# A change to a kernel

A Trainium2 kernel in raw Bass. Each change is traced through the code before it is run; then its result is given, and at the end why.

## The inputs

From the reference program:

~~~python
kernel_name = 'mk_decoder_postln_d1_seqx_r4_21fa3b'
~~~

The reference program's inputs, by name, type and shape:

~~~text
x: float32 [4, 512, 256]
ctx_1024: float32 [4, 1024, 256]
L0_attn_ln_gamma: float32 [256]
L0_attn_ln_beta: float32 [256]
L0_attn_q_gamma: float32 [64]
L0_attn_k_gamma: float32 [64]
L0_attn_w_q: float32 [256, 256]
L0_attn_w_k: float32 [256, 256]
L0_attn_w_v: float32 [256, 256]
L0_attn_w_o: float32 [256, 256]
L0_attn_b_o: float32 [256]
L0_xattn_cos: float32 [1024, 32]
L0_xattn_sin: float32 [1024, 32]
L0_xattn_ln_lat_g: float32 [256]
L0_xattn_ln_lat_b: float32 [256]
L0_xattn_ln_ctx_g: float32 [256]
L0_xattn_ln_ctx_b: float32 [256]
L0_xattn_Wq: float32 [256, 1024]
L0_xattn_Wkv: float32 [256, 2048]
L0_xattn_Wo: float32 [1024, 256]
L0_xattn_bo: float32 [256]
L0_ffn_g1: float32 [256]
L0_ffn_Wq: float32 [256, 256]
L0_ffn_Wdkv: float32 [256, 128]
L0_ffn_Wuk: float32 [128, 256]
L0_ffn_Wuv: float32 [128, 256]
L0_ffn_Wo: float32 [256, 256]
L0_ffn_g2: float32 [256]
L0_ffn_gate_w: float32 [256, 8]
L0_ffn_w1: float32 [8, 256, 512]
L0_ffn_w2: float32 [8, 512, 256]
~~~

## The kernel

This version passes the check below. Parts that the changes do not touch are left out, as marked.

~~~python
from contextlib import ExitStack
import numpy as np
import concourse.bass as bass
from concourse import mybir
ALU = mybir.AluOpType
ACT = mybir.ActivationFunctionType
AX = mybir.AxisListType
F32 = mybir.dt.float32
F32R = mybir.dt.float32r
I32 = mybir.dt.int32
BF16 = mybir.dt.bfloat16
P = 128
B, S, D = 4, 512, 256
KD = D // P
TB = S // P
NT = B * TB
UP = 16
RSQRT_MAGIC = 0x5F3759DF
def as32(ap):
    return ap.bitcast(F32)
class Chain:
    def __init__(self, eng, sem):
        self.eng, self.sem, self.n, self.base = eng, sem, 0, 0
    def start(self, base):
        self.n, self.base = 0, base
    def step(self, ins):
        self.n += 1
        ins.then_inc(self.sem, 1)
        self.eng.wait_ge(self.sem, UP + self.base + self.n)
# ... lines 30 to 37 left out
class Semaphores:
    def __init__(self, nc, ctx, names):
        self.of = {n: ctx.enter_context(nc.semaphore(n)) for n in names}
# ... lines 41 to 43 left out
class Scope:
    def __init__(self, nc, ctx, tag, sems):
        self.nc, self.ctx, self.tag, self.sems = nc, ctx, tag, sems
    def sb(self, name, shape, dt=F32):
        return self.ctx.enter_context(self.nc.sbuf_tensor(f"{self.tag}_{name}", shape, dt))
    def ps(self, name, shape, dt=F32):
        return self.ctx.enter_context(self.nc.psum_tensor(f"{self.tag}_{name}", shape, dt))
    def sem(self, name):
        return self.sems.of[f"{self.tag}_{name}"]
    def dma_sem(self, name):
        return self.ctx.enter_context(self.nc.semaphore(f"{self.tag}_{name}"))
def tile_of(x, t, n=1):
    return x[:, bass.ds(t, n), :]
def flat(ap):
    return ap.rearrange("p a n -> p (a n)")
# ... lines 59 to 61 left out
        last = nc.vector.bn_stats(st[:, i, :], x)
# ... lines 63 to 65 left out
        last = nc.vector.bn_aggr(mv[:, i, :], st[:, i, :])
    ch.step(last)
def layer_norm_stats(nc, ch, tiles, st, mv, rstd, tmp, eps):
    row_stats(nc, ch, tiles, st, mv, tmp)
    ch.step(nc.vector.tensor_scalar_add(mv[:, 0:len(tiles), 1], mv[:, 0:len(tiles), 1], eps))
    newton_rsqrt(nc, ch, rstd[:, 0:len(tiles)], mv[:, 0:len(tiles), 1], tmp[:, 0:len(tiles)], None)
LN_STEPS = 3 + RSQRT_STEPS
class Fills:
    def __init__(self, items, by_act):
        self.items = items
        self.no = {f: n for n, f in enumerate(items)}
        self.act = [sum(map(by_act, items[:n])) for n in range(len(items) + 1)]
        self.dve = [n - a for n, a in enumerate(self.act)]
        self.count = len(items)
        assert self.count % 2 == 0
AH, AD = 4, 64
# ... lines 82 to 89 stand in the diff
        w_lo = sc.sb("w_lo", [P, KD, 3 * D], F32R)
        wo = sc.sb("wo", [P, KD, D])
        g_in = sc.sb("g_in", [P, KD])
        b_in = sc.sb("b_in", [P, KD])
        gam = sc.sb("gam", [P, AG, AD])
        bo = sc.sb("bo", [P, D])
        st = sc.sb("st", [P, NT, 6])
        mv = sc.sb("mv", [P, NT, 2])
        rstd = sc.sb("rstd", [P, NT])
        tmp = sc.sb("tmp", [P, TB * AG])
# ... lines 100 to 107 left out
        v_next = sc.sb("v_next", [P, TB, D])
# ... lines 109 to 115 left out
        w_st = prob[:, 0:3, :].rearrange("p a n -> p (a n)").rearrange("p (k n) -> p k n", k=KD)
        pT = sc.sb("pT", [P, 2, TB, S])
        oT = sc.sb("oT", [P, KD, S])
        p_tp = sc.ps("p_tp", [P, 2, S])
        p_s = sc.ps("p_s", [P, 3, S])
# ... lines 121 to 128 stand in the diff
        qkv_full, qkv_free = sc.sem("qkv_full"), sc.sem("qkv_free")
        stacked = sc.sem("stacked")
        s_full, max_ready, exp_ready, norm_ready = (sc.sem(n) for n in ("s_full", "max_ready", "exp_ready", "norm_ready"))
        av_done, o_free = sc.sem("av_done"), sc.sem("o_free")
        y_full, y_added, v_ready = sc.sem("y_full"), sc.sem("y_added"), sc.sem("v_ready")
        N_ST = 3 * AH
        UN = AH * TB
# ... lines 136 to 141 left out
        first = Fills([f for u in sorted(next_fills) for f in next_fills[u]], by_act)
# ... lines 143 to 150 left out
        def _(sp):
            sp.dma_start(X[:, 0:NT, :], x_dram.rearrange("b (i p) d -> p (b i) d", p=P)).then_inc(x_loaded, 16)
            for n, w in enumerate((wqT, wkT, wvT)):
                sp.dma_start(w_st[:, :, n * D:(n + 1) * D], w.rearrange("(k p) n -> p k n", p=P)).then_inc(loaded, 16)
            sp.dma_start(wo[:, :, :], woT.rearrange("(k p) n -> p k n", p=P)).then_inc(loaded, 16)
            with nc.allow_non_contiguous_dma("small vectors"):
                sp.dma_start(g_in[:, :], ln_g.rearrange("(k p) -> p k", p=P)).then_inc(loaded, 16)
                sp.dma_start(b_in[:, :], ln_b.rearrange("(k p) -> p k", p=P)).then_inc(loaded, 16)
            for h in range(AG):
# ... lines 160 to 172 stand in the diff
                plan, _, act0, dve0 = c
                n = plan.no[f]
                pe.wait_ge(tp_free_act, UP + act0 + plan.act[max(n - 1, 0)])
                pe.wait_ge(tp_free_dve, UP + dve0 + plan.dve[max(n - 1, 0)])
                return p_tp[:, n % 2, :]
            def emptied(c, f):
                plan, _, act0, dve0 = c
                n = plan.no[f]
                pe.wait_ge(tp_free_act, UP + act0 + plan.act[n + 1])
                pe.wait_ge(tp_free_dve, UP + dve0 + plan.dve[n + 1])
# ... lines 183 to 209 left out
            def attention(b, more):
# ... lines 211 to 245 left out
                for i in range(TB):
                    bank = (p_s[:, 2, :], p_o)[i // 2]
                    cols = slice((i % 2) * D, (i % 2 + 1) * D)
                    for k in range(KD):
                        last = nc.tensor.matmul(bank[:, cols], oT[:, k, i * P:(i + 1) * P], wo[:, k, :], start=(k == 0), stop=(k == KD - 1))
# ... lines 251 to 259 stand in the diff
                turn(START, f, 0)
            emptied(START, ("ST", N_ST - 1))
            with pe.Fori(0, B - 1) as b:
                attention(b, True)
            attention(B - 1, False)
        @block.scalar
        def _(act):
            def out_of_bank(c, f, b):
# ... lines 268 to 275 left out
                elif f[0] == "ST":
                    act.wait_ge(s_full, UP + b * UN)
                    ins = nc.scalar.activation(stT[:, f[1], :], bank, ACT.Copy)
                else:
                    act.wait_ge(av_done, UP + b * AH + f[1] - 1)
                    ins = nc.scalar.activation(pT[:, f[1] % 2, f[2], :], bank, ACT.Copy)
                ins.then_inc(tp_free_act, 1)
            def qkv_out(i, b):
                act.wait_ge(qkv_full, UP + b * TB + i + 1)
                if i == 0:
                    act.wait_ge(stacked, UP + b)
                    act.wait_ge(v_ready, UP + b)
# ... lines 288 to 293 stand in the diff
                    act.wait_ge(av_done, UP + b * AH + 2 * k + 2)
                    act.wait_ge(y_full, UP + b * TB)
                    nc.scalar.activation(oT[:, k, :], p_o[:, :], ACT.Copy).then_inc(o_free, 1)
                for u in range(UN + 3):
                    if u < UN:
                        act.wait_ge(max_ready, UP + b * UN + u + 1)
                        act.wait_ge(av_done, UP + b * AH + u // TB - 2)
# ... lines 301 to 304 left out
                    if more:
                        for f in next_fills.get(u, []):
                            out_of_bank(c, f, b + 1)
                        if QKV_AT <= u < QKV_AT + TB:
                            qkv_out(u - QKV_AT, b + 1)
# ... lines 310 to 320 stand in the diff
                attention(b, True)
            attention(B - 1, False)
        @block.vector
        def _(dve):
            ch = Chain(dve, dve_steps)
            def out_of_bank(c, f, b):
# ... lines 327 to 330 left out
                dve.wait_ge(tp_full, UP + fills0 + n + 1)
# ... lines 332 to 381 left out
            def add_bias(t0, t1):
                ch.step(nc.vector.tensor_tensor(X[:, t0:t1, :], X[:, t0:t1, :], bo[:, :].unsqueeze(1).broadcast_to([P, t1 - t0, D]), ALU.add))
            def out_stats(t0, t1):
                layer_norm_stats(nc, ch, [X[:, t, :] for t in range(t0, t1)], st, mv, rstd, tmp, 1e-5)
            def out_norm(t0, t1):
                for t in range(t0, t1):
                    last = nc.vector.tensor_scalar(X[:, t, :], X[:, t, :], mv[:, t - t0, 0:1], rstd[:, t - t0:t - t0 + 1], ALU.subtract, ALU.mult)
                ch.step(last)
            def attention(b, more):
                c = counts(b, more)
                DONE = NT - TB
# ... lines 393 to 396 left out
                for u in range(UN + 3):
# ... lines 398 to 425 left out
                    else:
                        if u == 2:
                            add_bias(0, DONE)
                        if u == 4:
                            out_stats(0, DONE)
                        if u == 7:
                            out_norm(0, DONE)
                for i in range(TB):
                    dve.wait_ge(y_full, UP + b * TB + i // 2 * 2 + 2)
                    xi = flat(tile_of(X, b * TB + i))
                    bank = (p_s[:, 2, :], p_o)[i // 2]
# ... lines 437 to 456 stand in the diff
            stack_high()
            stack_low()
# ... lines 459 to 465 stand in the diff
                assert ch.n == loop_steps, (ch.n, loop_steps)
            ch.start(first_steps + (B - 1) * loop_steps)
            attention(B - 1, False)
            add_bias(NT - TB, NT)
            out_stats(NT - TB, NT)
            out_norm(NT - TB, NT)
XH, XD = 16, 64
XP = XH // 2
SC = 1024
CT = SC // P
# ... lines 476 to 492 stand in the diff
        bo = sc.sb("bo", [P, D])
# ... lines 494 to 500 stand in the diff
        rstd = sc.sb("rstd", [P, NL])
        tmp = sc.sb("tmp", [P, NL])
# ... lines 503 to 506 left out
        kv = sc.sb("kv", [P, 2, CT, 2 * P])
        t1 = sc.sb("t1", [P, 4, 2, XD])
        t2 = sc.sb("t2", [P, 4, 2, XD])
        stk = sc.sb("stk", [P, 2, CT, 2, P])
        kT = sc.sb("kT", [P, 2, SC], F32R)
        qT = sc.sb("qT", [P, 2, 2, S], F32R)
        ex = sc.sb("ex", [P, 4, 2, S])
        acc = sc.sb("acc", [P, 2, S])
# ... lines 515 to 528 stand in the diff
        p_bg = sc.ps("p_bg", [P, 2, S])
        m = {n: sc.sem(n) for n in XA_SEMS} | {n: sc.dma_sem(n) for n in XA_DMA_SEMS}
# ... lines 531 to 534 left out
        for p in range(XP):
# ... lines 536 to 545 left out
        NU = XP * PC
        LAST = NU - PC
# ... lines 548 to 555 left out
        no = {f: i for i, f in enumerate(order)}
        act_by = [sum(map(by_act, order[:i + 1])) for i in range(NF)]
        dve_by = [sum(map(by_dve, order[:i + 1])) for i in range(NF)]
        NA, NV = act_by[-1], dve_by[-1]
        assert NF % 2 == 0
# ... lines 561 to 573 stand in the diff
                    sp.dma_start(b_in[:, n, :], bb.rearrange("(k p) -> p k", p=P)).then_inc(m["c_loaded"], 16)
# ... lines 575 to 583 stand in the diff
                    for j in range(2):
                        sp.dma_start(as32(wqd[:, h % 2, :, j * XD:(j + 1) * XD]),
                                     as32(wq[:, :, :, h * XD:(h + 1) * XD].rearrange("p a k n -> p (a k) n"))).then_inc(wqd_loaded[h % 2], 16)
                    if prefetch and h == 2:
                        sp.wait_ge(m["cx_used"], UP + b + 1)
                        sp.dma_start(cx[:, :, :], ctx_dram[bass.ds(b + 1, 1), :, :].rearrange("b (t p) d -> p (b t) d", p=P))\
                            .then_inc(m["cx_loaded"], 16)
# ... lines 591 to 597 stand in the diff
            ROPES = 2 * XP
            with pool.Fori(0, B) as b:
                for r in range(ROPES):
                    p, q = divmod(r, 2)
                    pool.wait_ge(m["rot_ready"], UP + b * ROPES + r + 1)
                    nc.gpsimd.tensor_tensor(t1[:, :, :, 0:32], t1[:, :, :, 0:32], t2[:, :, :, 32:64], ALU.add)
                    nc.gpsimd.tensor_tensor(t1[:, :, :, 32:64], t1[:, :, :, 32:64], t2[:, :, :, 0:32], ALU.add).then_inc(m["kr_ready"], 1)
# ... lines 605 to 607 left out
                    nc.gpsimd.tensor_tensor(stk[:, p % 2, t, :, XD:P], t1[:, :, :, :], stk[:, p % 2, t, :, 0:XD], ALU.subtract)\
                        .then_inc(m["stk_ready"], 1)
        ROPES = 2 * XP
# ... lines 611 to 617 stand in the diff
                pe.wait_ge(m["bg_dve"], UP + b * NV + (dve_by[n - 2] if n >= 2 else dve_by[NF + n - 2] - NV))
                return p_bg[:, n % 2, :]
            def product(out, x, w, halves):
                steps = [(x[i], w[j], k) for i, j in halves for k in range(KD)]
                for n, (xx, ww, k) in enumerate(steps):
                    last = nc.tensor.matmul(out, xx(k), ww(k), start=(n == 0), stop=(n == len(steps) - 1))
                return last
            def background(f, b):
                out = fill(f, b)
                if f == ("T", 0):
                    pe.wait_ge(m["normed"], UP + b + 1)
# ... lines 629 to 715 left out
            with pe.Fori(0, B - 1) as b:
                batch(b, True)
            batch(B - 1, False)
# ... lines 719 to 726 stand in the diff
                n = no[f]
                act.wait_ge(m["bg_full"], UP + b * NF + n + 1)
                src = p_bg[:, n % 2, :]
                if f[0] == "T":
                    i = f[1]
                    if i < 4:
                        k, t = divmod(4 * i, CT)
# ... lines 734 to 796 left out
            with act.Fori(0, B - 1) as b:
                batch(b, True)
            batch(B - 1, False)
# ... lines 800 to 815 stand in the diff
                    return
                n = no[f]
                dve.wait_ge(m["bg_full"], UP + b * NF + n + 1)
# ... lines 819 to 832 left out
            def rotate(r, b):
# ... lines 834 to 839 left out
                nc.vector.tensor_tensor(t2[:, :, :, :], k4, s2[:, t, :].unsqueeze(2).broadcast_to([P, 4, 2, XD]), ALU.mult)\
                    .then_inc(m["rot_ready"], 1)
            def recip(k, j, b):
                cols = slice(j * (S // 2), (j + 1) * (S // 2))
                dve.wait_ge(m["sum_full"], UP + b * XH + 2 * k + 2)
                dve.wait_ge(m["oT_ready"], UP + b * XP + k)
                nc.vector.reciprocal(rcp[:, cols], p_sum[:, cols]).then_inc(m["sum_used"], 1)
            def divide(k, b):
                dve.wait_ge(m["sum_used"], UP + b * 2 * XP + 2 * k + 2)
                dve.wait_ge(m["o_out"], UP + b * XP + k + 1)
# ... lines 850 to 859 stand in the diff
            def stats_done():
                n = CT + TB
                nc.vector.memset(tmp[:, 0:1], 0.0)
                for i in range(n):
                    last = nc.vector.bn_aggr(mv[:, i, :], st[:, i, :])
                ch.step(last)
                ch.step(nc.vector.tensor_scalar_add(mv[:, 0:n, 1], mv[:, 0:n, 1], 1e-5))
# ... lines 867 to 873 left out
            def split_high(b):
                dve.wait_ge(m["bg_act"], UP + b * NA + act_by[5])
                dve.wait_ge(m["bg_dve"], UP + b * NV + dve_by[5])
                dve.wait_ge(m["bg_full"], UP + b * NF + 6)
                nc.vector.tensor_copy(lT_hi[:, :, :], lT).then_inc(m["cx_used"], 1)
                ch.step(nc.vector.tensor_copy(cT_hi[:, :, :], cT))
            def split_low():
# ... lines 881 to 887 stand in the diff
                        dve.wait_ge(m["exp_ready"], UP + b * NU + u + 1)
                        e = ex[:, u % 4, :, :]
                        nc.vector.tensor_scalar(e, e, LO, HI, ALU.max, ALU.min).then_inc(m["clipped"], 1)
                        dve.wait_ge(m["clipped"], UP + b * NU + u + 1)
                        if c >= 1:
                            base = b * 3 * XH + 3 * h
                            if c == 1:
                                dve.wait_ge(m["esum_ready"], UP + b * XH + h)
                                first = ex[:, (u - 1) % 4, :, :]
                            else:
                                dve.wait_ge(m["added"], UP + base + c - 1)
                                first = acc[:, :, :]
# ... lines 900 to 913 left out
                    if more:
# ... lines 915 to 920 left out
                        if u == LAST + 1:
                            dve.wait_ge(m["bg_full"], UP + (b + 1) * NF)
                            normalise(range(CT, CT + TB), b + 1).then_inc(m["normed"], 1)
                        for f in next_fills.get(u, []):
                            evacuate(f, b + 1)
                        if u == LAST + 4:
# ... lines 927 to 932 stand in the diff
                if more:
                    rotate(0, b + 1)
                    rotate(1, b + 1)
                    for f in first_fills[11:13]:
                        evacuate(f, b + 1)
                for i, x in enumerate(latents(b)):
# ... lines 939 to 971 stand in the diff
LG = LH // 4
MASKED = -1e30
KEPT = TB * (TB + 1) // 2 * P
FIRST = [i * (i + 1) // 2 * P for i in range(TB)]
# ... lines 976 to 982 stand in the diff
def latent_attention(nc, sems, X, ident, x2_dram, g_dram, w_q, w_dkv, w_uk, w_uv, w_o):
    with ExitStack() as ctx:
        sc = Scope(nc, ctx, "la", sems)
        w_hi = sc.sb("w_hi", [P, KD, D + LAT], F32R)
        w_lo = sc.sb("w_lo", [P, KD, D + LAT], F32R)
        u_hi = sc.sb("u_hi", [P, 2 * D], F32R)
        u_lo = sc.sb("u_lo", [P, 2 * D], F32R)
        wo = sc.sb("wo", [P, LG, D])
        g_in = sc.sb("g_in", [P, KD])
        st = sc.sb("st", [P, TB, 6])
        mv = sc.sb("mv", [P, TB, 2])
        rstd = sc.sb("rstd", [P, TB])
        tmp = sc.sb("tmp", [P, TB])
# ... lines 996 to 1000 left out
        ch_ = sc.sb("ch", [P, S], F32R)
# ... lines 1002 to 1015 left out
        w_st = flat(pT0[:, 0, :, :])[:, 0:KD * (D + LAT)].rearrange("p (k n) -> p k n", k=KD)
        u_st = pT0[:, 1, 0, :]
        pT = [pT0[:, :, :, :], big[:, 0:4 * 3 * S].rearrange("p (h t n) -> p h t n", h=4, t=3)]
        oT = sc.sb("oT", [P, LG, S])
# ... lines 1020 to 1024 left out
        m = {n: sc.sem(n) for n in LA_SEMS} | {n: sc.dma_sem(n) for n in LA_DMA_SEMS}
        T2, T3 = KD, KD + 2 * LP
        FILLS = T3 + 3 * LH
        HALF = FILLS // 2
        assert FILLS % 2 == 0
# ... lines 1030 to 1035 stand in the diff
        def _(sp):
            sp.dma_start(w_st[:, :, 0:D], w_q.rearrange("(k p) n -> p k n", p=P)).then_inc(m["loaded"], 16)
            sp.dma_start(w_st[:, :, D:D + LAT], w_dkv.rearrange("(k p) n -> p k n", p=P)).then_inc(m["loaded"], 16)
            sp.dma_start(u_st[:, 0:D], w_uk).then_inc(m["loaded"], 16)
            sp.dma_start(u_st[:, D:2 * D], w_uv).then_inc(m["loaded"], 16)
# ... lines 1041 to 1055 stand in the diff
            pool.wait_ge(m["pool_steps"], UP + 5)
            nc.gpsimd.affine_select(out=mask_b[:, :], in_=mask_b[:, :], compare_op=ALU.is_ge, fill=MASKED, base=0,
                                    pattern=[[-1, P]], channel_multiplier=1).then_inc(m["pool_steps"], 1)
            nc.gpsimd.affine_select(out=ident_b[:, :], in_=ident_b[:, :], compare_op=ALU.not_equal, fill=1.0, base=0,
                                    pattern=[[-1, P]], channel_multiplier=1).then_inc(m["pool_steps"], 1)
            with pool.Fori(0, B) as b:
                for h in range(LH):
                    pool.wait_ge(m["exp_ready"], UP + b * 3 * LH + 3 * h + 3)
                    pool.wait_ge(m["inverted"], UP + b * LH + h + 1)
                    pr = prob[:, h % NB_P, FIRST[TB - 1]:KEPT]
# ... lines 1066 to 1074 stand in the diff
                    return p_tp[:, n % 2, :]
                def emptied(n):
                    pe.wait_ge(m["tp_free_act"], UP + b * HALF + (n + 1) // 2)
                    pe.wait_ge(m["tp_free_dve"], UP + b * HALF + n // 2)
                pe.wait_ge(m["xn_ready"], UP + b + 1)
                for kk in range(KD):
                    bank = fill(kk)
                    for i in range(TB):
# ... lines 1083 to 1088 stand in the diff
                last.then_inc(m["c_full"], 1)
                for i in range(TB):
                    for n, (x, w, kk) in enumerate(steps):
# ... lines 1092 to 1095 left out
                for i in range(TB):
                    if i >= 2:
                        pe.wait_ge(m["qkv_free"], UP + b * (TB + 2) + i + 1)
                    for n, (x, w) in enumerate(((ch_, u_hi), (ch_, u_lo), (cl_, u_hi))):
# ... lines 1100 to 1105 stand in the diff
                    for i in range(TB):
                        last = nc.tensor.transpose(bank[:, i * P:(i + 1) * P], src[:, i, a % LP, :], ident[:, :])
                    last.then_inc(m["tp_full"], 1)
# ... lines 1109 to 1129 left out
                def values(g, j):
# ... lines 1131 to 1138 left out
                    if j == TB - 1:
                        last.then_inc(m["av_done"], 1)
# ... lines 1141 to 1146 left out
                    if s >= LAG + 4:
                        values((s - LAG) // 4 - 1, (s - LAG) % 4)
                for j in range(TB):
# ... lines 1150 to 1155 stand in the diff
                                                start=(g == 0), stop=(g == LG - 1))
# ... lines 1157 to 1163 stand in the diff
                nc.scalar.activation(xT[:, 0, :], p_tp[:, 0, :], ACT.Identity, scale=g_in[:, 0:1]).then_inc(m["tp_free_act"], 1)
                act.wait_ge(m["c_full"], UP + b + 1)
                nc.scalar.activation(cT[:, :], p_o[:, :], ACT.Copy).then_inc(m["o_free"], 1)
                act.wait_ge(m["qkv_full"], UP + b * (TB + 1) + 1)
                for n in range(2):
                    nc.scalar.activation(q[:, n:TB:2, :], p_s[:, n, :].rearrange("p (a d) -> p a d", a=2), ACT.Copy, scale=LD ** -0.5)\
                        .then_inc(m["qkv_free"], 1)
# ... lines 1171 to 1193 left out
                for s in range(LH + LAG):
# ... lines 1195 to 1206 left out
                    if s >= LAG + 8 and (s - LAG) % 4 == 0:
                        g = (s - LAG) // 4 - 2
                        act.wait_ge(m["av_done"], UP + b * LG + g + 1)
                        nc.scalar.activation(oT[:, g, :], p_o[:, :], ACT.Copy).then_inc(m["o_free"], 1)
                for g in range(LG - 2, LG):
                    act.wait_ge(m["av_done"], UP + b * LG + g + 1)
                    nc.scalar.activation(oT[:, g, :], p_o[:, :], ACT.Copy).then_inc(m["o_free"], 1)
# ... lines 1214 to 1227 stand in the diff
                ch.step(nc.vector.scalar_tensor_tensor(mv[:, :, 1], mv[:, :, 1], 1e-6, tmp[:, :], ALU.add, ALU.add))
                newton_rsqrt(nc, ch, rstd[:, :], mv[:, :, 1], tmp[:, :], None)
                for i in range(TB):
                    last = nc.vector.tensor_scalar(xn[:, i, :], xs[i], rstd[:, i:i + 1], None, ALU.mult)
                last.then_inc(m["xn_ready"], 1)
                dve.wait_ge(m["tp_full"], UP + b * FILLS + 2)
                nc.vector.tensor_scalar(xT[:, 1, :], p_tp[:, 1, :], g_in[:, 1:2], None, ALU.mult).then_inc(m["tp_free_dve"], 1)
                dve.wait_ge(m["tp_free_act"], UP + b * HALF + 1)
                dve.wait_ge(m["tp_free_dve"], UP + b * HALF + 1)
                ch.step(nc.vector.tensor_copy(xh[:, :, :], xT[:, :, :]))
                nc.vector.tensor_tensor(xl[:, :, :], xT[:, :, :], as32(xh[:, :, :]), ALU.subtract).then_inc(m["xs_ready"], 1)
# ... lines 1239 to 1285 left out
                        nc.vector.tensor_copy(pT[h // 4 % 2][:, h % 4, n, c0:S], p_tp[:, 1, c0:S]).then_inc(m["tp_free_dve"], 1)
# ... lines 1287 to 1304 left out
NE, EH = 8, 512
EC = EH // P
NB = NT // TB
ME_SEMS = ("dve_steps", "iota_ready", "xn_ready", "tp_full", "tp_free", "ts_ready", "lg_full", "diff_ready",
# ... lines 1309 to 1311 left out
def experts(nc, sems, X, ident, x2_dram, g_dram, gate_w, w1, w2, comb_dram, out):
    with ExitStack() as ctx:
        sc = Scope(nc, ctx, "me", sems)
# ... lines 1315 to 1317 left out
        st = sc.sb("st", [P, NT, 6])
        mv = sc.sb("mv", [P, NT, 2])
        rstd = sc.sb("rstd", [P, NT])
        tmp = sc.sb("tmp", [P, NT])
# ... lines 1322 to 1332 left out
        w_st = sc.sb("w_st", [P, 2, KD * EH])
        w_hi = sc.sb("w_hi", [P, 2, 2, KD * EH], F32R)
        w_lo = sc.sb("w_lo", [P, 2, 2, KD * EH], F32R)
# ... lines 1336 to 1345 left out
        w_loaded = m["w_loaded"]
        cb_loaded = [sc.dma_sem(f"cb_loaded{i}") for i in range(2)]
        NC = NB * EC
# ... lines 1349 to 1445 left out
        def _(dve):
# ... lines 1447 to 1490 left out
            STEPS = 2 + 4 * NC
            with dve.Fori(0, NE // 2) as ep:
# ... lines 1493 to 1498 left out
                    nc.vector.tensor_tensor(w_lo[:, j, :, :], w_st[:, :, :], as32(w_hi[:, j, :, :]), ALU.subtract).then_inc(m["w_split"], 1)
                def add(j, nb):
                    dve.wait_ge(m["y_full"], UP + ep * 2 * NB + j * NB + nb + 1)
                    xb = X[:, nb * TB:(nb + 1) * TB, :]
                    nc.vector.tensor_tensor(xb, p_y[:, nb % 2, :, :].rearrange("p a (c d) -> p (a c) d", d=D), xb, ALU.add).then_inc(m["y_added"], 1)
# ... lines 1504 to 1526 left out
def program(nc, x, w, out, until=9):
    with ExitStack() as ctx:
        X = ctx.enter_context(nc.sbuf_tensor("X", [P, NT, D], F32))
        ident = ctx.enter_context(nc.sbuf_tensor("ident", [P, P], F32))
        id_ready = ctx.enter_context(nc.semaphore("id_ready"))
        stored = ctx.enter_context(nc.semaphore("stored"))
        sems = Semaphores(nc, ctx, [f"{tag}_{n}" for tag, names in (("sa", SA_SEMS), ("xa", XA_SEMS), ("la", LA_SEMS), ("me", ME_SEMS))
                                    for n in names])
        with nc.Block() as block:
            @block.sync
            def _(sp):
                sems.raise_all(sp)
            @block.gpsimd
            def _(pool):
                nc.gpsimd.memset(ident[:, :], 0.0).then_inc(id_ready, 1)
# ... lines 1542 to 1553 stand in the diff
        if until >= 4:
            comb_dram = nc.dram_tensor("comb", [NE, NT * P], F32).ap()
            experts(nc, sems, X, ident, x2_dram, w["L0_ffn_g2"], w["L0_ffn_gate_w"], w["L0_ffn_w1"], w["L0_ffn_w2"], comb_dram, out)
            return
        with nc.Block() as block:
            @block.sync
            def _(sp):
                sp.dma_start(out.rearrange("b (i p) d -> p (b i) d", p=P), X[:, 0:NT, :]).then_inc(stored, 16)
# ... lines 1562 to 1579 left out
~~~

## The check

Each version is built for the chip and then run in the instruction-level simulator with its race detector on. The run must end, and the outputs must be finite and agree with the reference within bounds. A version can fail by a data race, a semaphore race, a deadlock, NaN or inf, wrong values, a read of memory that it has not written, or a refusal by the build. The simulator fills memory that was never written with NaN and refuses most reads of bytes that still belong to an earlier tile.

## Change 1, to the kernel above

~~~diff
--- before.py
+++ after.py
@@ -82,8 +82,8 @@
 AG = 2 * AH
 SA_SEMS = ("split_done", "dve_steps", "xn_ready", "xs_ready", "tp_full", "tp_free_act", "tp_free_dve", "qkv_full",
            "qkv_free", "stacked", "s_full", "max_ready", "exp_ready", "norm_ready", "av_done", "o_free", "y_full",
-           "y_added", "v_ready")
-def self_attention(nc, sems, X, ident, x_dram, ln_g, ln_b, q_g, k_g, wqT, wkT, wvT, woT, b_o):
+           "y_added", "v_ready", "later_split", "w_high")
+def self_attention(nc, sems, X, ident, later, ctx_dram, w_kv, w_q, x_dram, ln_g, ln_b, q_g, k_g, wqT, wkT, wvT, woT, b_o):
     with ExitStack() as ctx:
         sc = Scope(nc, ctx, "sa", sems)
         w_hi = sc.sb("w_hi", [P, KD, 3 * D], F32R)
@@ -121,8 +121,9 @@
         p_qk = sc.ps("p_qk", [P, S])
         p_v = sc.ps("p_v", [P, S])
         p_o = sc.ps("p_o", [P, S])
-        loaded, x_loaded = sc.dma_sem("loaded"), sc.dma_sem("x_loaded")
-        split_done = sc.sem("split_done")
+        loaded, x_loaded, later_loaded = sc.dma_sem("loaded"), sc.dma_sem("x_loaded"), sc.dma_sem("later_loaded")
+        later_split = sc.sem("later_split")
+        w_high, split_done = sc.sem("w_high"), sc.sem("split_done")
         dve_steps = sc.sem("dve_steps")
         xn_ready, xs_ready = sc.sem("xn_ready"), sc.sem("xs_ready")
         tp_full, tp_free_act, tp_free_dve = sc.sem("tp_full"), sc.sem("tp_free_act"), sc.sem("tp_free_dve")
@@ -160,13 +161,31 @@
                 g = q_g if h < AH else k_g
                 sp.dma_start(gam[:, h, :], g.unsqueeze(0).broadcast_to([P, AD])).then_inc(loaded, 16)
             sp.dma_start(bo[:, :], b_o.unsqueeze(0).broadcast_to([P, D])).then_inc(loaded, 16)
+            for n in range(3):
+                if n > 0:
+                    sp.wait_ge(later_split, UP + 2 * n)
+                if n < KD:
+                    for j in range(2):
+                        rows = w_kv[n * P:(n + 1) * P, j * XH * XD:(j + 1) * XH * XD]
+                        sp.dma_start(later.staged.rearrange("p (a n) -> p a n", a=XP)[:, :, j * P:(j + 1) * P],
+                                     rows.rearrange("p (a n) -> p a n", a=XP)).then_inc(later_loaded, 16)
+                else:
+                    sp.dma_start(later.staged.rearrange("p (k n) -> p k n", k=KD), w_q.rearrange("(k p) n -> p k n", p=P)).then_inc(later_loaded, 16)
+            sp.wait_ge(later_split, UP + 6)
+            sp.dma_start(later.cx[:, :, :], ctx_dram[0].rearrange("(t p) d -> p t d", p=P)).then_inc(later_loaded, 16)
+            sp.wait_ge(later_loaded, 32 * KD + 32)
         LOADS = 16 * (7 + AG)
         @block.gpsimd
         def _(pool):
-            with pool.Fori(0, B) as b:
-                pool.wait_ge(qkv_free, UP + (b + 1) * TB)
-                pool.wait_ge(av_done, UP + b * AH)
-                nc.gpsimd.tensor_copy(v[:, :, :], v_next[:, :, :]).then_inc(v_ready, 1)
+            pool.wait_ge(w_high, UP + 1)
+            nc.gpsimd.tensor_tensor(w_lo[:, :, :], w_st, as32(w_hi[:, :, :]), ALU.subtract).then_inc(split_done, 1)
+            parts = [(later.wkv_hi[:, k, :, :], later.wkv_lo[:, k, :, :], later.staged.rearrange("p (a n) -> p a n", a=XP)) for k in range(KD)]
+            parts += [(later.wq[:, 0, :, :], later.wq[:, 1, :, :], later.staged.rearrange("p (k n) -> p k n", k=KD))]
+            for n, (high, low, whole) in enumerate(parts):
+                pool.wait_ge(later_loaded, 32 * (n + 1) if n < KD else 32 * KD + 16)
+                nc.gpsimd.tensor_copy(high, whole).then_inc(later_split, 1)
+                pool.wait_ge(later_split, UP + 2 * n + 1)
+                nc.gpsimd.tensor_tensor(low, whole, as32(high), ALU.subtract).then_inc(later_split, 1)
         @block.tensor
         def _(pe):
             def fill(c, f):
@@ -251,9 +270,9 @@
                     last.then_inc(y_full, 1)
                 if more:
                     emptied(c, ("ST", N_ST - 1))
-            pe.wait_ge(split_done, UP + 1)
             for f in first.items[0:KD]:
                 turn(START, f, 0)
+            pe.wait_ge(split_done, UP + 1)
             for i in range(TB):
                 qkv(i, 0)
             for f in first.items[KD:]:
@@ -288,6 +307,9 @@
                 nc.scalar.activation(sq[:, i, :], p_qk[:, :], ACT.Square)
                 nc.scalar.activation(qk[:, i, :], p_qk[:, :], ACT.Copy)
                 nc.scalar.activation(v_next[:, i, :], p_v[:, 0:D], ACT.Copy).then_inc(qkv_free, 1)
+            def next_v(b):
+                act.wait_ge(qkv_free, UP + b * TB + TB)
+                nc.scalar.activation(v[:, :, :], v_next[:, :, :], ACT.Copy).then_inc(v_ready, 1)
             def attention(b, more):
                 c = counts(b, more)
                 def pair_out(k):
@@ -310,11 +332,15 @@
                     if u - 2 == TURN_AT[1]:
                         pair_out(0)
                 pair_out(AH // 2 - 1)
+                if more:
+                    next_v(b + 1)
             act.wait_ge(loaded, LOADS)
+            nc.scalar.activation(w_hi[:, :, :], w_st, ACT.Copy).then_inc(w_high, 1)
             for f in first.items[0:KD]:
                 out_of_bank(START, f, 0)
             for i in range(TB):
                 qkv_out(i, 0)
+            next_v(0)
             for f in first.items[KD:]:
                 out_of_bank(START, f, 0)
             with act.Fori(0, B - 1) as b:
@@ -437,20 +463,18 @@
                     last = nc.vector.tensor_tensor(xi, bank[:, (i % 2) * D:(i % 2 + 1) * D], xi, ALU.add)
                 last.then_inc(y_added, 1)
                 dve.wait_ge(y_added, UP + b + 1)
-            dve.wait_ge(loaded, LOADS)
             dve.wait_ge(x_loaded, 16)
             ch.start(0)
-            ch.step(nc.vector.tensor_copy(w_hi[:, :, :], w_st))
-            ch.step(nc.vector.tensor_scalar(gam[:, 0:AH, :], gam[:, 0:AH, :], AD ** -0.5, None, ALU.mult))
-            nc.vector.tensor_tensor(w_lo[:, :, :], w_st, as32(w_hi[:, :, :]), ALU.subtract).then_inc(split_done, 1)
             layer_norm_stats(nc, ch, [X[:, t, :] for t in range(NT)], st, mv, rstd, tmp, 1e-5)
             BEFORE = ch.n
             normalised(0)
+            dve.wait_ge(loaded, LOADS)
             for f in first.items[0:KD]:
                 out_of_bank(START, f, 0)
             split_rows(START)
             for i in range(TB):
                 square_sums(i, 0)
+            ch.step(nc.vector.tensor_scalar(gam[:, 0:AH, :], gam[:, 0:AH, :], AD ** -0.5, None, ALU.mult))
             rms()
             scale_heads()
             gains()
@@ -459,7 +483,7 @@
             stack_twice()
             for f in first.items[KD:]:
                 out_of_bank(START, f, 0)
-            first_steps, loop_steps = ch.n, ch.n - BEFORE + UN
+            first_steps, loop_steps = ch.n, ch.n - BEFORE - 1 + UN
             with dve.Fori(0, B - 1) as b:
                 ch.start(first_steps + b * loop_steps)
                 attention(b, True)
@@ -476,17 +500,23 @@
 HC = CT // 2
 PC = 2 * HC
 CLIP = 11.0
-XA_SEMS = ("cx_used", "w_split", "dve_steps", "normed", "xs_ready", "bg_full", "bg_act", "bg_dve", "rot_ready",
+XA_SEMS = ("cx_used", "dve_steps", "normed", "xs_ready", "bg_full", "bg_act", "bg_dve", "rot_ready",
            "kr_ready", "khi_ready", "stk_ready", "pool_steps", "s_full", "exp_ready", "clipped", "y_added", "added",
            "esum_ready", "sum_full", "sum_used", "av_done", "o_out", "oT_ready", "y_full")
-XA_DMA_SEMS = ("w_loaded", "c_loaded", "cx_loaded")
-def cross_attention(nc, sems, X, ident, ctx_dram, cos, sin, lat_g, lat_b, ctx_g, ctx_b, w_q, w_kv, w_o, b_o):
+XA_DMA_SEMS = ("c_loaded", "cx_loaded")
+class CrossWeights:
+    def __init__(self, nc, ctx, sems):
+        sc = Scope(nc, ctx, "xw", sems)
+        self.wq = sc.sb("wq", [P, 2, KD, XH * XD], F32R)
+        self.wkv_hi = sc.sb("wkv_hi", [P, KD, XP, 2 * P], F32R)
+        self.wkv_lo = sc.sb("wkv_lo", [P, KD, XP, 2 * P], F32R)
+        self.cx = sc.sb("cx", [P, CT, D])
+        self.staged = flat(self.cx[:, :, :])
+def cross_attention(nc, sems, X, ident, weights, ctx_dram, cos, sin, lat_g, lat_b, ctx_g, ctx_b, w_o, b_o):
     with ExitStack() as ctx:
         sc = Scope(nc, ctx, "xa", sems)
-        wq = sc.sb("wq", [P, 2, KD, XH * XD], F32R)
+        wq, wkv_hi, wkv_lo, cx = weights.wq, weights.wkv_hi, weights.wkv_lo, weights.cx
         wqd = sc.sb("wqd", [P, 2, 2 * KD, P], F32R)
-        wkv_hi = sc.sb("wkv_hi", [P, KD, XP, 2 * P], F32R)
-        wkv_lo = sc.sb("wkv_lo", [P, KD, XP, 2 * P], F32R)
         wo = sc.sb("wo", [P, XP, D])
         g_in = sc.sb("g_in", [P, 2, KD])
         b_in = sc.sb("b_in", [P, 2, KD])
@@ -494,7 +524,6 @@
         c2 = sc.sb("c2", [P, CT, XD])
         s2 = sc.sb("s2", [P, CT, XD])
         ones = sc.sb("ones", [P, XD])
-        cx = sc.sb("cx", [P, CT, D])
         NL = max(CT + TB, NT)
         st = sc.sb("st", [P, NL, 6])
         mv = sc.sb("mv", [P, NL, 2])
@@ -515,14 +544,10 @@
         esum = sc.sb("esum", [P, S])
         rcp = sc.sb("rcp", [P, S])
         oT = sc.sb("oT", [P, XP, S])
-        ex_flat = ex[:, :, :, :].rearrange("p a b n -> p (a b n)")
-        oT_flat = oT[:, :, :].rearrange("p a n -> p (a n)")
         stk_flat = [stk[:, j, :, :, :].rearrange("p t h n -> p (t h n)") for j in range(2)]
         cT = stk_flat[0].rearrange("p (k n) -> p k n", k=KD)
         lT = stk_flat[1][:, 0:KD * S].rearrange("p (k n) -> p k n", k=KD)
         ln = stk_flat[1][:, KD * S:KD * S + TB * D].rearrange("p (i d) -> p i d", d=D)
-        wkv_st = oT_flat.rearrange("p (k a n) -> p k a n", k=KD, a=XP)
-        wq_st = ex_flat[:, 0:KD * XH * XD].rearrange("p (k n) -> p k n", k=KD)
         p_s = sc.ps("p_s", [P, 2, 2, S])
         p_o = sc.ps("p_o", [P, S])
         p_sum = sc.ps("p_sum", [P, S])
@@ -561,13 +586,6 @@
         block = ctx.enter_context(nc.Block())
         @block.sync
         def _(sp):
-            for k in range(KD):
-                rows = w_kv[k * P:(k + 1) * P, :]
-                for j in range(2):
-                    sp.dma_start(wkv_st[:, k, :, j * P:(j + 1) * P],
-                                 rows[:, j * XH * XD:(j + 1) * XH * XD].rearrange("p (a n) -> p a n", a=XP)).then_inc(m["w_loaded"], 16)
-            sp.dma_start(wq_st, w_q.rearrange("(k p) n -> p k n", p=P)).then_inc(m["w_loaded"], 16)
-            sp.dma_start(wo[:, :, :], w_o.rearrange("(k p) n -> p k n", p=P)).then_inc(m["w_loaded"], 16)
             with nc.allow_non_contiguous_dma("small vectors"):
                 for n, (g, bb) in enumerate(((ctx_g, ctx_b), (lat_g, lat_b))):
                     sp.dma_start(g_in[:, n, :], g.rearrange("(k p) -> p k", p=P)).then_inc(m["c_loaded"], 16)
@@ -575,9 +593,8 @@
                 for j in range(2):
                     sp.dma_start(c2[:, :, j * 32:(j + 1) * 32], cos.rearrange("(t p) d -> p t d", p=P)).then_inc(m["c_loaded"], 16)
                     sp.dma_start(s2[:, :, j * 32:(j + 1) * 32], sin.rearrange("(t p) d -> p t d", p=P)).then_inc(m["c_loaded"], 16)
+            sp.dma_start(wo[:, :, :], w_o.rearrange("(k p) n -> p k n", p=P)).then_inc(m["c_loaded"], 16)
             sp.dma_start(bo[:, :], b_o.unsqueeze(0).broadcast_to([P, D])).then_inc(m["c_loaded"], 16)
-            sp.dma_start(cx[:, :, :], ctx_dram[0].rearrange("(t p) d -> p t d", p=P)).then_inc(m["cx_loaded"], 16)
-            sp.wait_ge(m["w_split"], UP + 1)
             def query_weights(b, prefetch):
                 for h in range(XH):
                     sp.wait_ge(m["bg_full"], UP + b * NF + (no[("Q", h - 2)] if h >= 2 else no[("Q", XH + h - 2)] - NF) + 1)
@@ -591,7 +608,7 @@
             with sp.Fori(0, B - 1) as b:
                 query_weights(b, True)
             query_weights(B - 1, False)
-        W_LOADS, C_LOADS = 16 * (2 * KD + 2), 16 * 9
+        C_LOADS = 16 * 10
         @block.gpsimd
         def _(pool):
             nc.gpsimd.memset(ones[:, :], 1.0).then_inc(m["pool_steps"], 1)
@@ -611,7 +628,6 @@
         @block.tensor
         def _(pe):
             pe.wait_ge(m["pool_steps"], UP + 1)
-            pe.wait_ge(m["w_split"], UP + 2)
             def fill(f, b):
                 n = no[f]
                 pe.wait_ge(m["bg_act"], UP + b * NA + (act_by[n - 2] if n >= 2 else act_by[NF + n - 2] - NA))
@@ -719,8 +735,6 @@
         @block.scalar
         def _(act):
             act.wait_ge(m["c_loaded"], C_LOADS)
-            act.wait_ge(m["w_loaded"], W_LOADS)
-            act.wait_ge(m["w_split"], UP + 2)
             def evacuate(f, b):
                 if not by_act(f):
                     return
@@ -800,16 +814,6 @@
         @block.vector
         def _(dve):
             ch = Chain(dve, m["dve_steps"])
-            dve.wait_ge(m["c_loaded"], C_LOADS)
-            dve.wait_ge(m["w_loaded"], W_LOADS)
-            nc.vector.tensor_copy(wq[:, 0, :, :], wq_st)
-            nc.vector.tensor_scalar(s2[:, :, 32:64], s2[:, :, 32:64], -1.0, None, ALU.mult)
-            ch.step(nc.vector.tensor_copy(wkv_hi[:, :, :, :], wkv_st))
-            nc.vector.tensor_tensor(wq[:, 1, :, :], wq_st, as32(wq[:, 0, :, :]), ALU.subtract).then_inc(m["w_split"], 1)
-            for k in range(KD):
-                last = nc.vector.tensor_tensor(wkv_lo[:, k, :, :], wkv_st[:, k, :, :], as32(wkv_hi[:, k, :, :]), ALU.subtract)
-            last.then_inc(m["w_split"], 1)
-            dve.wait_ge(m["w_split"], UP + 2)
             LO, HI = float(np.exp(np.float32(-CLIP))), float(np.exp(np.float32(CLIP)))
             def evacuate(f, b):
                 if not by_dve(f):
@@ -850,10 +854,10 @@
                 nc.vector.tensor_tensor(oT[:, k, :], oT[:, k, :], rcp[:, :], ALU.mult).then_inc(m["oT_ready"], 1)
             def latents(b):
                 return [flat(tile_of(X, b * TB + i)) for i in range(TB)]
-            def stats(n, b):
+            def stats(n, b, first=False):
                 nc.vector.memset(tmp[:, 0:1], 0.0)
-                if n == 0:
-                    dve.wait_ge(m["cx_loaded"], b * 16 + 16)
+                if n == 0 and not first:
+                    dve.wait_ge(m["cx_loaded"], b * 16)
                 for i in range(4 * n, 4 * n + 4):
                     last = nc.vector.bn_stats(st[:, i, :], cx[:, i, :] if i < CT else latents(b)[i - CT])
                 ch.step(last)
@@ -881,7 +885,16 @@
                 nc.vector.tensor_tensor(lT_lo[:, :, :], lT, as32(lT_hi[:, :, :]), ALU.subtract)
                 nc.vector.tensor_tensor(cT_lo[:, :, :], cT, as32(cT_hi[:, :, :]), ALU.subtract).then_inc(m["xs_ready"], 1)
             STEPS = 3 + 2 + RSQRT_STEPS + 1
+            def add_bias(t0, t1):
+                ch.step(nc.vector.tensor_tensor(X[:, t0:t1, :], X[:, t0:t1, :], bo[:, :].unsqueeze(1).broadcast_to([P, t1 - t0, D]), ALU.add))
+            def out_stats(t0, t1):
+                layer_norm_stats(nc, ch, [X[:, t, :] for t in range(t0, t1)], st, mv, rstd, tmp, 1e-5)
+            def out_norm(t0, t1):
+                for t in range(t0, t1):
+                    last = nc.vector.tensor_scalar(X[:, t, :], X[:, t, :], mv[:, t - t0, 0:1], rstd[:, t - t0:t - t0 + 1], ALU.subtract, ALU.mult)
+                ch.step(last)
             def batch(b, more):
+                DONE = NT - TB
                 for u in range(NU + 2):
                     h, c = divmod(u, HC)
                     if u < NU:
@@ -927,6 +940,13 @@
                             split_high(b + 1)
                         if u == LAST + 5:
                             split_low()
+                    else:
+                        if u == LAST + 1:
+                            add_bias(0, DONE)
+                        if u == LAST + 3:
+                            out_stats(0, DONE)
+                        if u == LAST + 5:
+                            out_norm(0, DONE)
                 recip(XP - 1, 0, b)
                 recip(XP - 1, 1, b)
                 divide(XP - 1, b)
@@ -939,33 +959,32 @@
                     dve.wait_ge(m["y_full"], UP + b * TB + i + 1)
                     last = nc.vector.tensor_tensor(x, p_s[:, i // 2, i % 2, 0:D], x, ALU.add)
                 last.then_inc(m["y_added"], 1)
-            ch.start(1)
+                dve.wait_ge(m["y_added"], UP + b + 1)
+            ch.start(0)
             for n in range(3):
-                stats(n, 0)
+                stats(n, 0, first=True)
             stats_done()
             normalise(range(CT + TB), 0).then_inc(m["normed"], 1)
+            dve.wait_ge(m["c_loaded"], C_LOADS)
             for f in first_fills[0:6]:
                 evacuate(f, 0)
             split_high(0)
             split_low()
+            ch.step(nc.vector.tensor_scalar(s2[:, :, 32:64], s2[:, :, 32:64], -1.0, None, ALU.mult))
             rotate(0, 0)
             rotate(1, 0)
             for f in first_fills[10:13]:
                 evacuate(f, 0)
-            assert ch.n == STEPS, (ch.n, STEPS)
+            assert ch.n == STEPS + 1, (ch.n, STEPS)
             with dve.Fori(0, B - 1) as b:
                 ch.start(1 + (b + 1) * STEPS)
                 batch(b, True)
                 assert ch.n == STEPS, (ch.n, STEPS)
+            ch.start(1 + B * STEPS)
             batch(B - 1, False)
-            ch.start(1 + B * STEPS)
-            dve.wait_ge(m["y_added"], UP + B)
-            ch.step(nc.vector.tensor_tensor(X[:, :, :], X[:, :, :], bo[:, :].unsqueeze(1).broadcast_to([P, NT, D]), ALU.add))
-            tiles = [X[:, t, :] for t in range(NT)]
-            layer_norm_stats(nc, ch, tiles, st, mv, rstd, tmp, 1e-5)
-            for t, x in enumerate(tiles):
-                last = nc.vector.tensor_scalar(x, x, mv[:, t, 0:1], rstd[:, t:t + 1], ALU.subtract, ALU.mult)
-            ch.step(last)
+            add_bias(NT - TB, NT)
+            out_stats(NT - TB, NT)
+            out_norm(NT - TB, NT)
 LH, LD = 16, 16
 LAT = 128
 LP = LH // 2
@@ -976,7 +995,7 @@
 NB_P = 4
 LAG = NB_P - 1
 NB_S = 5
-LA_SEMS = ("w_split", "dve_steps", "pool_steps", "xn_ready", "xs_ready", "tp_full", "tp_free_act", "tp_free_dve",
+LA_SEMS = ("w_high", "w_split", "dve_steps", "pool_steps", "xn_ready", "xs_ready", "tp_full", "tp_free_act", "tp_free_dve",
            "c_full", "cs_ready", "qkv_full", "qkv_free", "stacked", "s_full", "max_ready", "exp_ready", "inverted",
            "normed_pool", "normed_dve", "av_done", "o_free", "y_full")
 LA_DMA_SEMS = ("loaded", "x2_stored")
@@ -1030,6 +1049,8 @@
         BANKS = [[(3, 0)], [(2, P), (0, 0)], [(1, 0)]]
         NQ = TB
         assert 3 * (LH - 1) >= NB_S
+        W_LOADS = 16 * 5
+        LOADS = W_LOADS + 16 * 4
         TURN = {0: (0, 0), 1: (1, P), 3: (1, 0), 2: (2, 2 * P)}
         block = ctx.enter_context(nc.Block())
         @block.sync
@@ -1041,15 +1062,18 @@
             with nc.allow_non_contiguous_dma("small vector"):
                 sp.dma_start(g_in[:, :], g_dram.rearrange("(k p) -> p k", p=P)).then_inc(m["loaded"], 16)
             sp.dma_start(x2_dram, X[:, :, :]).then_inc(m["x2_stored"], 16)
-            sp.wait_ge(m["pool_steps"], UP + 2)
+            sp.wait_ge(m["pool_steps"], UP + 1)
+            sp.wait_ge(m["loaded"], W_LOADS)
             rows = w_o.rearrange("(g a p) n -> a p g n", a=4, p=LD)
             for a in range(4):
                 sp.dma_start(wo[32 * a:32 * a + LD, :, :], rows[a]).then_inc(m["loaded"], 16)
-        LOADS = 16 * 9
         @block.gpsimd
         def _(pool):
+            nc.gpsimd.memset(wo[:, :, :], 0.0).then_inc(m["pool_steps"], 1)
+            pool.wait_ge(m["w_high"], UP + 1)
+            nc.gpsimd.tensor_tensor(u_lo[:, :], u_st, as32(u_hi[:, :]), ALU.subtract)
+            nc.gpsimd.tensor_tensor(w_lo[:, :, :], w_st, as32(w_hi[:, :, :]), ALU.subtract).then_inc(m["w_split"], 1)
             nc.gpsimd.memset(v[:, :, :, :], 0.0).then_inc(m["pool_steps"], 1)
-            nc.gpsimd.memset(wo[:, :, :], 0.0).then_inc(m["pool_steps"], 1)
             nc.gpsimd.memset(as32(qT[:, :, :]), 0.0).then_inc(m["pool_steps"], 1)
             nc.gpsimd.memset(mask_b[:, :], 0.0).then_inc(m["pool_steps"], 1)
             nc.gpsimd.memset(ident_b[:, :], 0.0).then_inc(m["pool_steps"], 1)
@@ -1066,9 +1090,6 @@
                     nc.gpsimd.tensor_tensor(pr, pr, ri[:, h, TB - 1:TB].broadcast_to([P, S]), ALU.mult).then_inc(m["normed_pool"], 1)
         @block.tensor
         def _(pe):
-            pe.wait_ge(m["w_split"], UP + 1)
-            pe.wait_ge(m["pool_steps"], UP + 7)
-            pe.wait_ge(m["loaded"], LOADS)
             with pe.Fori(0, B) as b:
                 def fill(n):
                     pe.wait_ge(m["tp_free_dve" if n % 2 else "tp_free_act"], UP + b * HALF + n // 2)
@@ -1083,6 +1104,7 @@
                         last = nc.tensor.transpose(bank[:, i * P:(i + 1) * P], xn[:, i, kk * P:(kk + 1) * P], ident[:, :])
                     last.then_inc(m["tp_full"], 1)
                 pe.wait_ge(m["xs_ready"], UP + b + 1)
+                pe.wait_ge(m["w_split"], UP + 1)
                 steps = [(x, w, kk) for x, w in ((xh, w_hi), (xh, w_lo), (xl, w_hi)) for kk in range(KD)]
                 for n, (x, w, kk) in enumerate(steps):
                     last = nc.tensor.matmul(p_o[:, :], w[:, kk, D:D + LAT], x[:, kk, :], start=(n == 0), stop=(n == len(steps) - 1))
@@ -1100,6 +1122,7 @@
                         last = nc.tensor.matmul(p_s[:, 2 + i % 2, :], x[:, i * P:(i + 1) * P], w[:, :], start=(n == 0), stop=(n == 2))
                     last.then_inc(m["qkv_full"], 1)
                 pe.wait_ge(m["stacked"], UP + b + 1)
+                pe.wait_ge(m["pool_steps"], UP + 7)
                 for a in range(2 * LP):
                     bank = fill(T2 + a)
                     src = kst if a < LP else qst
@@ -1150,6 +1173,7 @@
                     values(LG - 1, j)
                 pe.wait_ge(m["o_free"], UP + (b + 1) * (LG + 1))
                 pe.wait_ge(m["exp_ready"], UP + (b + 1) * 3 * LH)
+                pe.wait_ge(m["loaded"], LOADS)
                 for i in range(TB):
                     for g in range(LG):
                         last = nc.tensor.matmul(p_s[:, i // 2, (i % 2) * D:(i % 2 + 1) * D], oT[:, g, i * P:(i + 1) * P], wo[:, g, :],
@@ -1157,7 +1181,9 @@
                 last.then_inc(m["y_full"], 1)
         @block.scalar
         def _(act):
-            act.wait_ge(m["loaded"], LOADS)
+            act.wait_ge(m["loaded"], W_LOADS)
+            nc.scalar.activation(w_hi[:, :, :], w_st, ACT.Copy)
+            nc.scalar.activation(u_hi[:, :], u_st, ACT.Copy).then_inc(m["w_high"], 1)
             act.wait_ge(m["pool_steps"], UP + 7)
             with act.Fori(0, B) as b:
                 act.wait_ge(m["tp_full"], UP + b * FILLS + 1)
@@ -1214,14 +1240,9 @@
         @block.vector
         def _(dve):
             ch = Chain(dve, m["dve_steps"])
-            dve.wait_ge(m["loaded"], LOADS)
-            nc.vector.tensor_copy(u_hi[:, :], u_st[:, :])
-            ch.step(nc.vector.tensor_copy(w_hi[:, :, :], w_st[:, :, :]))
-            nc.vector.tensor_tensor(u_lo[:, :], u_st[:, :], as32(u_hi[:, :]), ALU.subtract)
-            nc.vector.tensor_tensor(w_lo[:, :, :], w_st[:, :, :], as32(w_hi[:, :, :]), ALU.subtract).then_inc(m["w_split"], 1)
             STEPS = 4 + RSQRT_STEPS + 4
             with dve.Fori(0, B) as b:
-                ch.start(1 + b * STEPS)
+                ch.start(b * STEPS)
                 xs = [flat(tile_of(X, b * TB + i)) for i in range(TB)]
                 row_stats(nc, ch, xs, st, mv, tmp)
                 ch.step(nc.vector.tensor_tensor(tmp[:, :], mv[:, :, 0], mv[:, :, 0], ALU.mult))
@@ -1542,12 +1563,15 @@
                 pool.wait_ge(id_ready, 1)
                 nc.gpsimd.affine_select(out=ident[:, :], in_=ident[:, :], compare_op=ALU.not_equal, fill=1.0, base=0,
                                         pattern=[[-1, P]], channel_multiplier=1).then_inc(id_ready, 1)
-        self_attention(nc, sems, X, ident, x, w["L0_attn_ln_gamma"], w["L0_attn_ln_beta"], w["L0_attn_q_gamma"], w["L0_attn_k_gamma"],
+        shared = ctx.enter_context(ExitStack())
+        weights = CrossWeights(nc, shared, sems)
+        self_attention(nc, sems, X, ident, weights, w["ctx_1024"], w["L0_xattn_Wkv"], w["L0_xattn_Wq"], x, w["L0_attn_ln_gamma"], w["L0_attn_ln_beta"], w["L0_attn_q_gamma"], w["L0_attn_k_gamma"],
                        w["L0_attn_w_q"], w["L0_attn_w_k"], w["L0_attn_w_v"], w["L0_attn_w_o"], w["L0_attn_b_o"])
         if until >= 2:
-            cross_attention(nc, sems, X, ident, w["ctx_1024"], w["L0_xattn_cos"], w["L0_xattn_sin"], w["L0_xattn_ln_lat_g"], w["L0_xattn_ln_lat_b"],
-                            w["L0_xattn_ln_ctx_g"], w["L0_xattn_ln_ctx_b"], w["L0_xattn_Wq"], w["L0_xattn_Wkv"], w["L0_xattn_Wo"],
+            cross_attention(nc, sems, X, ident, weights, w["ctx_1024"], w["L0_xattn_cos"], w["L0_xattn_sin"], w["L0_xattn_ln_lat_g"], w["L0_xattn_ln_lat_b"],
+                            w["L0_xattn_ln_ctx_g"], w["L0_xattn_ln_ctx_b"], w["L0_xattn_Wo"],
                             w["L0_xattn_bo"])
+        shared.close()
         if until >= 3:
             x2_dram = nc.dram_tensor("x2", [P, NT, D], F32).ap()
             latent_attention(nc, sems, X, ident, x2_dram, w["L0_ffn_g1"], w["L0_ffn_Wq"], w["L0_ffn_Wdkv"], w["L0_ffn_Wuk"], w["L0_ffn_Wuv"], w["L0_ffn_Wo"])
~~~

### Trace

1. The hunks, in order.
 - SA head: names `later_split` and `w_high` added; new parameters.
 - SA semaphores: DMA semaphore `later_loaded`.
 - SA sync and pool: cross-attention weights staged through `later.staged` into `wkv_hi`, `wkv_lo`, `wq`; then `cx`. Pool computes `w_lo`; its `v` copy goes.
 - SA PE: `split_done` wait moved behind the first turns.
 - SA ACT: `next_v`, `w_hi`.
 - SA DVE: splits removed, `loaded` wait later, `gam` scaling later, `loop_steps` minus 1.
 - XA: `CrossWeights`; staging, `w_loaded` and `w_split` removed; `wo` counted in `c_loaded`; output norm for 12 tiles moved into the last batch; chain bases changed.
 - LA: `w_high`; `W_LOADS` and `LOADS`; pool memset order and low split; PE waits moved; ACT high split; DVE `loaded` wait and splits removed; chain base 0.
 - program: `shared` stack around the first two phases.

2. SA staging shapes. `staged` is 8*256 = 2048 elements. With a = 8 it is [P,8,256], and each half [P,8,128] matches `rows` of 1024 columns. With k = 2 it is [P,2,1024], matching `wq[:, 0]`. GpSimd touches only SBUF here, as the Trainium skill requires on its PSUM page. Shapes close.

3. SA staging counts. Pool first waits 32. Copy raises `later_split` to 17, pool waits 17, subtract makes 18. SP waits 16+2 = 18 before refilling, so both readers are done. The middle trip has 64, 19, 20; the last has 80, 21, 22. SP waits 22 before loading `cx` over the stage, then waits 32*2+32 = 96 = six DMAs of 16. Each wait is met only by the full sum of what has been issued, so partial DMA counts do no harm.

4. SA split. ACT waits `loaded` at LOADS, writes `w_hi`, increments `w_high`; pool waits 17, reads `w_st` and `w_hi`, writes `w_lo`, increments `split_done`; PE waits 17 before `qkv(i, 0)`. Could `prob`, which `w_st` aliases, be overwritten early? Softmax output needs scores, which need `qkv`, which is behind `split_done`. Closed.

5. SA `next_v`. `next_v(0)` waits `qkv_free` at 16+4 and makes `v_ready` 17. In attention(0), `qkv_out(0, 1)` waits `v_ready` 17, so `v_next` has been copied. `next_v(1)` follows `pair_out(1)`, whose `av_done` wait is 16+0+2*1+2 = 20, all four heads, so no reader of `v` remains. The last batch makes no copy. Closed.

6. SA vector. Is `gam`, `g_in` or `bo` read before loading? `dve.wait_ge(loaded, LOADS)` stands before `out_of_bank`. The body of `normalised` is left out. The `gam` step falls after BEFORE but is not in the loop, so the minus 1 accounts for it.

7. XA. C_LOADS: four small vectors, four of `c2`/`s2`, `wo`, `bo` = 10. DVE waits for it before evacuating, ACT at its start; PE reaches `wo` only after those evacuations. `cx` for batch 0 is complete before the earlier block ends; for batch 1 `stats` waits 16, the first prefetch's count. The chain runs STEPS+1, then bases 1+(b+1)*STEPS, then 1+4*STEPS for the last batch: continuous. In the last batch `add_bias(0, DONE)` touches tiles 0 to 11 while its latents are 12 to 15; the new `y_added` wait orders the earlier sums. Closed.

8. Space. 16+16+16+8 = 56 KiB of `CrossWeights` is now live in SA too. Declarations there are left out, so the total cannot be formed.

9. LA pool. `wo` memset gives 17 and SP waits UP+1 = 17 before writing rows. Then `v` 18, `qT` 19, masks 20 and 21, wait 21, selects 22 and 23 = UP+7. SP also waits `loaded` 80 before adding four more, so the 80 wait is not met by mixed increments. ACT waits 80, writes `w_hi` and `u_hi`; pool subtracts; PE waits `w_split` before the first weight matmul. The staged bytes in `pT0` are overwritten only after PE has passed this. Closed.

10. LA `g_in`. It is written by the fifth `loaded` DMA: `sp.dma_start(g_in[:, :], ...)`. Two engines read it. ACT: `scale=g_in[:, 0:1]`, after `act.wait_ge(m["loaded"], W_LOADS)`. DVE: `nc.vector.tensor_scalar(xT[:, 1, :], p_tp[:, 1, :], g_in[:, 1:2], ...)`. What orders the DVE read behind the DMA now that `dve.wait_ge(m["loaded"], LOADS)` is removed?

11. Walk for b = 0. DVE runs `row_stats`, the mean correction, `newton_rsqrt` and the `xn` products. These read X, `st`, `mv`, `rstd` and `tmp`, and wait on `dve_steps`, which in this block only DVE raises. It increments `xn_ready` to 17, then waits `tp_full` at 16+2 = 18. PE formerly waited `w_split`, `pool_steps` and `loaded` before its loop; all three have gone from there. Now it waits `xn_ready` 17, then `fill(0)` on `tp_free_act` 16+0 and `fill(1)` on `tp_free_dve` 16+0, both met by the initial value, transposes twice, and raises `tp_full` to 18. It needs `ident`, from an earlier block, and `xn`, from DVE.

12. Could ACT or pool supply the order indirectly? PE's first wait tied to the loads is the one on `xs_ready`, which DVE raises after this read; the wait on `w_split` comes after it. DVE's own `wait_ge(m["tp_free_act"], ... + 1)`, which would follow ACT's load wait, stands after the `g_in` read. PE's `loaded` wait is at the output projection. The printed lines from `newton_rsqrt` to the read run without a gap. So no semaphore path leads from the `g_in` DMA to the DVE read in batch 0. Later batches are ordered through `tp_free_act`.

13. Is a DMA that has been issued early enough? The Trainium skill's DMA page says the ordering a kernel author has is the completion semaphore, here unwaited. The transfer is fifth in a line of loads, while DVE does statistics first, so the data may well have landed in time; the order is still missing.

14. Other moved LA waits. DVE writes after `xT` pass `tp_free_act`, and ACT had waited `pool_steps` UP+7, so the memsets are ordered before them. The `loaded` wait before `wo` matmuls is in place. The DVE chain base 0 matches the removed single step.

15. Weighing. The SA and XA re-plumbing closes where printed. The fault is in LA: the DVE read of `g_in[:, 1:2]` against SP's DMA write, unordered on every schedule. Should the read come before the bytes land, it would also be a read of unwritten memory, but that depends on timing. A reported data race on `g_in` in the latent attention is the forecast.

Verdict before the run: it fails with a data race (chance of passing: 5 in 100).

### Result

The version failed with a data race.

~~~text
RaceCondition: Single-core race (core 0)
READ(la_g_in) without proper synchronization with prior op WRITE(la_g_in) that updates la_loaded to 80, but this READ only waited on la_loaded >= 0. The prior op is SDMA packets on HWDGE queue of SP (qSPDynamicHW) engines 0,1,2,3,4,5,6,7,8,9,10,11,12,13,14,15 (#167 on engine 0).
Prior Instruction I-9573 :  SP DMACopy out=[dt.float32@la_g_in_set:[[2, 128], [1, 2], [1, 1]]] in=[dt.float32@in_L0_ffn_g1_set:[[1, 128], [128, 2], [1, 1]]] queue=qSPDynamicHW mode=Copy oob_is_err=True cce_op=AluOpType.bypass single_packet=False ant_dge_precooked=True  update:S[la_loaded]+=16
Current Instruction I-11266 : DVE TensorScalarPtr wait:S[la_tp_full]>=R[DVE_tmp_11263] out=[dt.float32@la_xT_set+512:[[1024, 128], [1, 512]]] in=[dt.float32@la_p_tp_set+512:[[1024, 128], [1, 512]], dt.float32@la_g_in_set+1:[[2, 128], [1, 1]]] op0=AluOpType.mult reverse0=False op1=AluOpType.bypass reverse1=False apply_transpose=False is_tensor_scalar_addr=False is_scalar_tensor_tensor=False is_tensor_tensor_scan=False negate_second_output=False  update:S[la_tp_free_dve]++1
~~~

## Trying a fix

Steps 10 to 12 found this fault: the READ is the DVE TensorScalarPtr on `g_in[:, 1:2]`, the WRITE is SP's fifth `la_loaded` DMA, which brings it to 80. The repair supplies `W_LOADS` on DVE, just before the read, so the statistics still precede the wait.

~~~diff
--- before.py
+++ after.py
@@ -1253,4 +1253,5 @@
                 last.then_inc(m["xn_ready"], 1)
                 dve.wait_ge(m["tp_full"], UP + b * FILLS + 2)
+                dve.wait_ge(m["loaded"], W_LOADS)
                 nc.vector.tensor_scalar(xT[:, 1, :], p_tp[:, 1, :], g_in[:, 1:2], None, ALU.mult).then_inc(m["tp_free_dve"], 1)
                 dve.wait_ge(m["tp_free_act"], UP + b * HALF + 1)
~~~

DVE now waits for 80, the full sum of the first five DMAs. The four `wo` DMAs are issued only after SP's own wait for 80, so they cannot fill that count, and later batches pass at once. SP's loads need nothing from DVE, so no cycle arises, and neither space nor step counts change. The remaining risk is a second race that the first report hid, in the latent attention or in left-out lines. Chance of passing: 85 in 100.

The patched version passed the check.

The pass confirms that the wait for 80 closes the `g_in` race and that the check finds nothing behind it; the patched version was not run on a chip. It cures the fault and keeps the whole change: the vector engine's statistics and `xn` products for batch 0 still stand before the wait. The wait is repeated in each of the B trips, though only the first needs it. One wait before the loop would also do, but would hold those statistics back.

## Why change 1 failed

Before the change, `dve.wait_ge(m["loaded"], LOADS)`, with LOADS at 144, stood ahead of the loop and protected every vector read of loaded data. PE's own `loaded` and `w_split` waits before its loop gave a second order, through `tp_full`; the change moved those too.

The rule comes from the Trainium skill's DMA page: data is known to have landed only at the full completion count. A chip has no such order either, so a late transfer would give a wrong scale; how often is not run.

The trace in hindsight. The cause is the one forecast. Steps 10 to 12 decided it, and they hold. Recounted: 80 for five loads, `tp_full` 18 before the read, six staging DMAs making 96, `pool_steps` 23 after the selects. The patched version passes with only this wait added, so the check finds no fault in the re-plumbing of steps 2 to 7, the space question of step 8 or the moved waits of steps 9 and 14; no run tested those hunks alone. Steps 6 and 8 rested partly on left-out lines and said so. Step 11 also relies on `newton_rsqrt` and part of `row_stats`, whose bodies are left out.

To carry over. When a wait on a shared load semaphore is removed or moved later, list every buffer that those DMAs fill, small vectors such as `g_in` included. Check that each reader which the wait ordered, on its own engine or through another semaphore, still has some path from the full completion count. Check the first loop trip separately, since later trips may be ordered by another semaphore.
